# A change to a kernel

A Trainium2 kernel in Tile. Each change is traced through the code before it is run; then its result is given, and at the end why.

## The inputs

From the reference program:

~~~python
kernel_name = 'mk_decoder_preln_d2_seqx_r4_5f9f77'
~~~

The reference program's inputs, by name, type and shape:

~~~text
x: float32 [8, 112, 512]
ctx_2048: float32 [8, 375, 512]
mask_BxS2_ik0: int32 [8, 375]
mask_BxS2_bk0: bool [8, 375]
L0_attn_wq: float32 [512, 512]
L0_attn_bq: float32 [512]
L0_attn_wk: float32 [512, 512]
L0_attn_bk: float32 [512]
L0_attn_wv: float32 [512, 512]
L0_attn_bv: float32 [512]
L0_attn_wo: float32 [512, 512]
L0_attn_bo: float32 [512]
L0_xattn_Wq: float32 [512, 512]
L0_xattn_bq: float32 [512]
L0_xattn_Wk: float32 [512, 512]
L0_xattn_bk: float32 [512]
L0_xattn_Wv: float32 [512, 512]
L0_xattn_bv: float32 [512]
L0_xattn_Wo: float32 [512, 512]
L0_xattn_bo: float32 [512]
L0_xattn_ln_gamma: float32 [512]
L0_xattn_ln_beta: float32 [512]
L0_xattn_residual_scale: float32 []
L0_ffn_ln1_w: float32 [512]
L0_ffn_ln2_w: float32 [512]
L0_ffn_Wq: float32 [512, 4096]
L0_ffn_Wk: float32 [512, 512]
L0_ffn_Wv: float32 [512, 512]
L0_ffn_Wo: float32 [4096, 512]
L0_ffn_Wr: float32 [512, 32]
L0_ffn_expert_bias: float32 [32]
L0_ffn_Wg: float32 [32, 512, 256]
L0_ffn_Wu: float32 [32, 512, 256]
L0_ffn_Wd: float32 [32, 256, 512]
L0_ffn_Wsg: float32 [512, 256]
L0_ffn_Wsu: float32 [512, 256]
L0_ffn_Wsd: float32 [256, 512]
L1_attn_Wq: float32 [512, 512]
L1_attn_Wk: float32 [512, 512]
L1_attn_Wv: float32 [512, 512]
L1_attn_Wo: float32 [512, 512]
L1_attn_learnable_bias: float32 [32, 256]
L1_attn_softmax_offset: float32 [32]
L1_xattn_norm_w: float32 [512]
L1_xattn_wq: float32 [512, 512]
L1_xattn_wk: float32 [512, 512]
L1_xattn_wv: float32 [512, 512]
L1_xattn_wo: float32 [512, 512]
L1_xattn_wg: float32 [512, 512]
L1_ffn_w_gate: float32 [2048, 512]
L1_ffn_w_up: float32 [2048, 512]
L1_ffn_w_down: float32 [512, 2048]
~~~

## The kernel

This version passes the check below. Parts that the changes do not touch are left out, as marked.

~~~python
from contextlib import ExitStack, contextmanager
from functools import partial
from itertools import chain
import numpy as np
import concourse.bass as bass
import concourse.tile as tile
from concourse import mybir
from concourse._compat import with_exitstack
from concourse.masks import make_causal_mask, make_identity
FP = mybir.dt.float32
BF = mybir.dt.bfloat16
U8 = mybir.dt.uint8
# ... lines 13 to 17 left out
P = 128
B, S, D = 8, 112, 512
S2 = 375
NT = B * S
NTT = NT // P
HALF = NT // 2
HB = B // 2
KC = D // P
NKC = 3
KEYS = S2 // NKC
TAIL = 96
EARLY = S2 - TAIL
NEXP, NI, TOPK = 32, 256, 8
NBLK_MIN = NT * TOPK // P
NBLK = (NT * TOPK - NEXP) // P + NEXP
NWB = 6
NROWS = 4
SLOTS_MIN = 66
SLOTS = -(-NBLK // NWB) * NWB
# ... lines 37 to 40 left out
def decoder(ctx: ExitStack, tc: tile.TileContext, a, out: bass.AP):
# ... lines 42 to 58 left out
    V, A, G, T = (Engine(e) for e in (nc.vector, nc.scalar, nc.gpsimd, nc.tensor))
# ... lines 60 to 68 left out
    sm = ctx.enter_context(tc.tile_pool(name="sm", bufs=3))
    rowp = ctx.enter_context(tc.tile_pool(name="rowp", bufs=3))
    work = [None]
    ps = ctx.enter_context(tc.tile_pool(name="ps", bufs=2, space=PSUM))
    @contextmanager
    def phase(name, waits="pool"):
        with tc.tile_pool(name=name, bufs=1, reuse_waits=waits) as stay, tc.tile_pool(
            name=f"{name}w", bufs=2, reuse_waits=waits
        ) as w:
            work[0] = w
            yield stay
    bank = [ps.tile([P, 512], FP, tag=f"bank{i}", name=f"bank{i}", bufs=1) for i in range(8)]
    turns = {"mm": 0, "sc": 0, "tp": 0}
    def turn(what):
        turns[what] += 1
        return turns[what] % 2
# ... lines 85 to 97 left out
    def four_heads(lhs, rhs, m, n):
        for c in range(KC):
            for j in range(4):
                rows = slice(32 * j, 32 * j + 32)
# ... lines 102 to 153 left out
    def row_scales(src, root=rsqrt, terms=(ONCE,)):
# ... lines 155 to 160 left out
    def normed(dst, src, mvr, scale=None):
        V.tensor_scalar(dst, src, mvr[:, 0:1], mvr[:, 2:3] if scale is None else scale,
                        ALU.subtract, ALU.mult)
    def transpose_tile(hT, src, t, weight=None):
# ... lines 165 to 187 left out
        pp = mm_ps()
# ... lines 189 to 194 left out
    def project_T_all(dst, hT, w, bias=None):
# ... lines 196 to 210 left out
    def value_tile(rows, nh, dh, tag, chunks=1):
# ... lines 212 to 247 left out
        pp = mm_ps()
        matmul_k(pp, lambda k: hT[:, k, t * P : (t + 1) * P], lambda k: w[:, k, :], n)
        return pp
    def self_values(hT, w, b, va, nh, dh, bias=None):
        pp = mm_ps()
        matmul_k(pp[:S, :], lambda k: hT[:, k, b * S : (b + 1) * S], lambda k: w[:, k, :])
        src = pp[:S, :].rearrange("p (h e) -> p h e", e=dh)
# ... lines 255 to 260 left out
    def normed_exps(scores, scale, less, n):
        probs = []
# ... lines 263 to 293 left out
    def all_of(pieces):
        while True:
            try:
                next(pieces)
            except StopIteration as end:
                return end.value
    def l0_self_attention():
        wq, wk_, wv, wo = (load_w(a[n], n) for n in ("a0_wq", "a0_wk", "a0_wv", "a0_wo"))
        with phase("a0") as p0:
# ... lines 303 to 308 left out
            qT = p0.tile([P, KC, NT], FP, tag="qT", name="qT")
            kT = p0.tile([P, KC, NT], FP, tag="kT", name="kT")
            oT = p0.tile([P, KC, NT], FP, tag="oT", name="oT")
            def project(half):
                for dst, w, bias in ((qT, wq, bq0), (kT, wk_, bk0)):
                    for c in range(KC):
                        pp = project_T(hT, w, c, half)
                        A.activation(dst[:, c, half * HALF : (half + 1) * HALF], pp, AF.Identity,
                                     bias=bias[:, c : c + 1])
# ... lines 318 to 337 left out
            for b in range(B):
                tok = slice(b * S, (b + 1) * S)
                scores = four_heads(lambda c: qT[:, c, tok], lambda c: kT[:, c, tok], S, S)
                probs = normed_exps(scores, 32.0**-0.5, lambda j: causal4, S)
                va = values(b)
                next(beside)
                if waiting is not None:
                    averages_of(oT, *waiting)
                    finished[0] = b
                next(beside)
                waiting = b, va, probs
            averages_of(oT, *waiting)
# ... lines 350 to 388 left out
    def any_early():
        with tc.tile_pool(name="early", bufs=1) as tmp:
            return counted_early(tmp)
    def counted_early(tmp):
# ... lines 393 to 401 left out
        rows = tmp.tile([KEYS, 1], FP, tag="emr", name="emr")
# ... lines 403 to 405 left out
        pp = sc_ps()
# ... lines 407 to 437 left out
    def l0_cross_attention(early, y):
        wq, wk_, wv, wo = (load_w(a[n], n) for n in ("c0_wq", "c0_wk", "c0_wv", "c0_wo"))
        with phase("c0") as p0:
            qT = p0.tile([P, KC, NT], FP, tag="qT", name="qT")
# ... lines 442 to 471 left out
            oT = p0.tile([P, KC, NT], FP, tag="oT", name="oT")
            project_T_all(qT, hT, wq, bq1)
            hT = new_hT()
            def project_out(t, bank, root):
                pp = bank()
                matmul_k(pp, lambda k: oT[:, k, t * P : (t + 1) * P], lambda k: wo[:, k, :])
                d = work[0].tile([P, D], FP, tag="d", name="d")
# ... lines 479 to 489 left out
            LATE = 4
            def queries_by_head(b):
                qbd = work[0].tile([P, KC, 4, S], FP, tag="kbd", name="qbd", bufs=1)
                for c in range(KC):
                    block_diagonal(qbd[:, c], qT[:, c, b * S : (b + 1) * S], mask4, 4)
# ... lines 495 to 502 left out
            def finish(b, po):
                turn_outputs(oT, b, outputs(po), tp_ps())
            def from_last_keys(stay):
# ... lines 506 to 511 left out
                V.tensor_scalar_mul(bvs[TAIL:, :], bvs[TAIL:, :], float(EARLY))
# ... lines 513 to 518 left out
                for pT in pTs:
                    A.activation(pT[TAIL:].rearrange("p c q -> p (c q)"), far[TAIL:, :], AF.Exp)
                vas = [stay.tile([TAIL + 1, 16, 33], FP, tag=f"vat{i}", name=f"vat{i}")
                       for i in range(2)]
                for va in vas:
                    G.memset(va[:TAIL, :, 32:33], 1.0)
                    G.memset(va[TAIL:, :, 32:33], float(EARLY))
# ... lines 526 to 535 left out
                def average(b, va):
                    for j in range(4):
                        pT = pTs[4 * (b % 2) + j]
                        for c in range(KC):
                            h = 4 * c + j
                            T.matmul(po[h // 8][:S, h % 8 * 33 : h % 8 * 33 + 33], pT[:, c, :],
# ... lines 542 to 544 left out
                tiles = [early_tile(t) for t in range(LATE)]
                def go_on(t):
                    if 0 <= t < LATE:
                        next(tiles[t], None)
                with in_order():
                    for b in range(B):
                        scores = four_heads(lambda c: kT[:, c, b, :],
                                            lambda c: qT[:, c, b * S : (b + 1) * S], TAIL, S)
                        for j, sc in enumerate(scores):
                            pT = pTs[4 * (b % 2) + j][:TAIL]
                            V.tensor_scalar(pT, sc, -lim, lim, ALU.max, ALU.min)
                            A.activation(pT, pT, AF.Exp, bias=mbias[:, b : b + 1],
                                         scale=mscale[:, b : b + 1])
                        go_on(b - 5)
                        va = values(b)
                        if turning is not None:
                            turn_outputs(oT, *turning, tp_ps())
# ... lines 562 to 564 left out
                        if waiting is not None:
# ... lines 566 to 568 left out
                    turn_outputs(oT, *turning, tp_ps())
                    turning = average(*waiting)
                    go_on(LATE - 1)
                    go_on(LATE - 1)
                    turn_outputs(oT, *turning, tp_ps())
            def from_all_keys():
                mbias, mscale = mask_terms(a["c0_mask"], KEYS, B * NKC, "ma")
                for b in range(B):
# ... lines 577 to 581 left out
                    for c in range(KC):
                        pT = work[0].tile([KEYS, NKC, 4, S], FP, tag="pTx", name="pTx", bufs=1)
                        for kc in range(NKC):
                            i = b * NKC + kc
                            sc = sc_ps()
                            T.matmul(
# ... lines 588 to 592 left out
                            A.activation(e, e, AF.Exp, bias=mbias[:, i : i + 1],
                                         scale=mscale[:, i : i + 1])
                        if pending is not None:
# ... lines 596 to 599 left out
                for t in range(LATE):
# ... lines 601 to 603 left out
            late = [(all_of(project_out(t, mm_ps, rsqrt)), t) for t in range(LATE, NTT)]
        return hT, late
    def by_early(early, name, last_keys, all_keys):
        n = nc.values_load(early[0:1, 0:1], min_val=0, max_val=B * S2)
        outer = work[0]
        with tc.If(n < 1) as no_early:
            with tc.tile_pool(name=f"{name}s", bufs=1) as stay, tc.tile_pool(name=f"{name}t", bufs=2) as w:
                work[0] = w
                last_keys(stay)
        with no_early.Else():
            with tc.tile_pool(name=f"{name}a", bufs=2) as w:
                work[0] = w
                all_keys()
        work[0] = outer
    far_keys = tc.dram_tile([P, KC, B, TAIL], FP, name="far_keys")
    far_values = tc.dram_tile([TAIL, B, D], FP, name="far_values")
    def last_contexts(pool, half):
        cT = pool.tile([P, HB, KC, TAIL], FP, tag=f"cTk{half}", name=f"cTk{half}")
        for i in range(HB):
            nc.sync.dma_start(cT[:, i], a["ctxT"][half * HB + i][:, :, EARLY:])
# ... lines 624 to 636 left out
        pp = tp_ps()
# ... lines 638 to 643 left out
    def block_norm(y, t, root):
# ... lines 645 to 650 left out
        A.activation(y[t], x[t], AF.Identity, bias=shift, scale=mvr[:, 2:3])
        return xn
    def l0_block(yp, y, hT, late):
        weights = tc.dram_tile([NEXP * P, 3 * KC * NI], FP, name="weights")
        accs = [tc.dram_tile([NT + P, D], FP, name=f"acc{i}") for i in range(2)]
# ... lines 656 to 659 left out
    def rope_halves(dst, pp):
        src = pp.rearrange("p (b q) -> p b q", q=S)
        d = dst.rearrange("p (b q) -> p b q", q=S)
        V.tensor_tensor(d, src, cos0.unsqueeze(1).to_broadcast([P, HB, S]), ALU.mult)
        qs = work[0].tile([P, HB, S], FP, tag="qs", name="qs")
# ... lines 665 to 670 left out
    def l0_block_attention(y, hT, late, weights, prepare):
        wk_, wv = load_w(a["f0_wk"], "f0_wk"), load_w(a["f0_wv"], "f0_wv")
        with phase("f0", "tile") as p0:
            kT = p0.tile([P, 4, NT], FP, tag="kT", name="kT")
            def new_queries(hg):
                qT = p0.tile([P, 4, NT], FP, tag="qT", name="qT", bufs=2)
                return qT, load_w(a["f0_wq"][hg], "f0_wq")
            def project_queries(qT, wq, i):
                half, j = i // 4, i % 4
                rope_halves(qT[:, j, half * HALF : (half + 1) * HALF], project_T(hT, wq, j, half))
            qT, wq = new_queries(0)
            v = p0.tile([S, B, D], FP, tag="v", name="v")
            for half in range(2):
                for g in range(4):
                    rope_halves(kT[:, g, half * HALF : (half + 1) * HALF], project_T(hT, wk_, g, half))
                for j in range(4):
                    project_queries(qT, wq, 4 * half + j)
# ... lines 688 to 694 left out
            def probabilities(hg, qT, b):
                sc = sc_ps()
                tok = slice(b * S, (b + 1) * S)
                for j in range(4):
                    T.matmul(
                        sc[:S, j * S : (j + 1) * S], qT[:, j, tok], kT[:, hg // 2, tok],
                        start=True, stop=True,
                    )
                s = work[0].tile([S, 4, S], FP, tag="s", name="s", bufs=4)
# ... lines 704 to 717 left out
            def average(hg, oT, b, s):
# ... lines 719 to 721 left out
                T.matmul(
# ... lines 723 to 725 left out
                A.copy(
                    oT[:, :, b * S : (b + 1) * S], po[:, : 4 * S].rearrange("p (j q) -> p j q", j=4)
                )
            def project_out(oT, wo, t):
                V.tensor_tensor(y[t], y[t], project_rows(oT, wo, t), ALU.add)
            halves = [a[n].rearrange("e p k n -> (e p) (k n)") for n in ("e0_wg", "e0_wu", "e0_wd")]
            def gather_weights(step, s):
                r = slice(step * P // 2, (step + 1) * P // 2)
                nc.sync.dma_start(weights[step * P // 2 : step * P // 2 + 1, :: KC * NI], s[:1, 0, :3])
                for i, src in enumerate(halves):
                    nc.sync.dma_start(weights[r, i * KC * NI : (i + 1) * KC * NI], src[r, :])
            waiting, finished = [], []
            for hg in range(8):
                wo = load_w(a["f0_wo"][hg], "f0_wo")
                oT = p0.tile([P, 4, NT], FP, tag="oT", name="oT", bufs=2)
# ... lines 741 to 744 left out
                for b in range(B):
                    waiting.append((hg, oT, b, probabilities(hg, qT, b)))
# ... lines 747 to 751 left out
                    if b < NTT:
                        finished.append((oT, wo, b))
                    if len(finished) > LAG:
                        project_out(*finished.pop(0))
                qT = qT_next
# ... lines 757 to 760 left out
    def rmsnorm_rows_T(hT, rows, src, weight):
        for t in range(NTT):
            sq = sc_ps()
            c = sm.tile([P, 2], FP, tag="rms", name="rms", bufs=8)
            A.activation(sq, src[t], AF.Square, scale=D**-0.5, accum_out=c[:, 0:1])
# ... lines 766 to 768 left out
            nc.sync.dma_start(rows[t * P : (t + 1) * P, :D], xn)
            transpose_tile(hT, xn, t, weight)
    def expert_constants(pool, accs):
# ... lines 772 to 775 left out
        wgus = wp.tile([P, 2, KC, NI], FP, tag="w", name="wgus")
# ... lines 777 to 779 left out
        nc.sync.dma_start(wds, a["e0_wsd"])
        zero = normed_rows()
        G.memset(zero, 0.0)
        for acc in accs:
            nc.sync.dma_start(acc[NT:, :], zero)
# ... lines 785 to 790 stand in the diff
            wr, ebias, wgus, wds = constants
            def counted(name, rows, n, base, step, mult, dtype=FP, pool=None):
                c = (pool or sp).tile([rows, n], dtype, tag=name, name=name)
                G.iota(c, pattern=[[step, n]], base=base, channel_multiplier=mult,
                       allow_small_or_imprecise_dtypes=True)
# ... lines 796 to 798 left out
            G.iota(buffer, pattern=[[0, SLOTS // NWB], [1, NWB]], base=0, channel_multiplier=0,
                   allow_small_or_imprecise_dtypes=True)
            turn = sp.tile([P, SLOTS], FP, tag="turn", name="turn")
            G.iota(turn, pattern=[[1, SLOTS // NWB], [0, NWB]], base=0, channel_multiplier=0,
                   allow_small_or_imprecise_dtypes=True)
            steps = counted("steps", P, (SLOTS - SLOTS_MIN) // NWB, SLOTS_MIN, NWB, 0)
# ... lines 805 to 807 left out
            spare = counted("spare", P, 1, NT, 1, 1)
            ones = sp.tile([P, P], BF, tag="ones", name="ones")
            G.memset(ones, 1.0)
            before = sp.tile([P, P], BF, tag="before", name="before")
# ... lines 812 to 823 left out
                nc.sync.dma_start(accs[0][t * P : (t + 1) * P, :], y[t])
            lg = mm_ps()
            for t in range(NTT):
                matmul_k(lg[:, t * NEXP : (t + 1) * NEXP],
                         lambda k: hT[:, k, t * P : (t + 1) * P], lambda k: wr[:, k, :])
# ... lines 829 to 835 stand in the diff
                G.indirect_dma_start(
                    dst, None, table, bass.IndirectOffsetOnAxis(ap=index, axis=0),
                    bounds_check=bound, oob_is_err=False,
                )
            def load_rows(i):
                gather(rows[i % NROWS], hrows, row_in[:, i : i + 1])
            def load_weights(i):
                gather(wbuf[i % NWB].rearrange("p m n -> p (m n)"), weights, wrow[:, i : i + 1],
                       NEXP * P - 1)
            hs = sp.tile([P, 2, NT], FP, tag="hid", name="hid")
            rank, few = o_ps()
            names = rank
            def shared_matmuls():
                for ic in range(2):
                    for half in range(2):
# ... lines 851 to 853 left out
                        for m, pp in ((0, pg), (1, pu)):
                            for k in range(KC):
                                T.matmul(pp[:, :HALF], wgus[:, m, k, ns], hT[:, k, tok],
                                         start=(k == 0), stop=(k == KC - 1))
                                if m == 1 and k == KC - 1:
                                    products.append((hs[:, ic, tok], pg[:, :HALF], pu[:, :HALF]))
# ... lines 860 to 871 left out
            with in_order():
# ... lines 873 to 888 left out
                T.matmul(few[:NEXP, :1], earlier[:, NTT, :], ones[:, :1], start=True, stop=True)
                T.matmul(rank[:, : NTT * NEXP], before, chosen.rearrange("p t e -> p (t e)"),
                         start=True, stop=False)
                T.matmul(rank[:, : NTT * NEXP], ones,
# ... lines 893 to 903 left out
                T.matmul(few[:, :NEXP], nblks, before[:NEXP, :NEXP], start=True, stop=True)
                T.matmul(few[:NEXP, NEXP : NEXP + 1], upto, nblks[:, :1], start=True, stop=True)
                T.matmul(few[:, NEXP + 1 : NEXP + 2], nblks, ones[:NEXP, :1], start=True, stop=True)
# ... lines 907 to 910 left out
                longer = sm.tile([P, (SLOTS - SLOTS_MIN) // NWB], FP, tag="longer", name="longer")
# ... lines 912 to 914 left out
                V.tensor_scalar_add(quarter, quarter, float(SLOTS_MIN // NWB))
                block = sp.tile([P, SLOTS], FP, tag="block", name="block")
                V.scalar_tensor_tensor(block, buffer, quarter, turn, ALU.mult, ALU.add)
# ... lines 918 to 922 left out
                T.matmul(few[:, :SLOTS], ones[:NEXP, :], ended, start=True, stop=True)
# ... lines 924 to 936 left out
                same = sp.tile([P, SLOTS - NWB], FP, tag="same", name="same")
                V.tensor_tensor(same, owner[:, NWB:], owner[:, : SLOTS - NWB], ALU.is_equal)
                V.scalar_tensor_tensor(wrow[:, NWB:], same, float(NEXP * P), wrow[:, NWB:],
# ... lines 940 to 976 left out
                def add_names(t, atlow, athigh):
                    for k in range(TOPK):
                        T.matmul(names[:, :SLOTS], atlow[:, k, :], athigh[:, k, :],
# ... lines 980 to 1015 left out
                wbuf.append(act.tile([P, 3, KC * NI], FP, tag="hT", name="wbh"))
                for i in range(3, NWB - 1):
                    load_weights(i)
                for t in range(NTT):
                    o = work[0].tile([P, D], FP, tag="ob", name="os", bufs=3)
# ... lines 1021 to 1023 left out
            def turned(i):
                h = rows[i % NROWS]
                tp = tp_ps()
                for c in range(KC):
                    T.transpose(tp[:, c * P : (c + 1) * P], h[:, c * P : (c + 1) * P], ident)
                hbT = work[0].tile([P, KC, P], FP, tag="hbT", name="hbT", bufs=4)
# ... lines 1030 to 1034 left out
            def hidden(i, hbT):
                wgu = wbuf[i % NWB][:, :2].rearrange("p m (k n) -> p m k n", k=KC)
# ... lines 1037 to 1041 left out
                sg = work[0].tile([P, 2 * P], FP, tag="sg", name="sgb")
                A.activation(sg, gu[:, : 2 * P], AF.Silu)
                hid = work[0].tile([P, 2, P], FP, tag="hidb", name="hidb", bufs=3)
                V.tensor_tensor(hid.rearrange("p c q -> p (c q)"), sg, gu[:, 2 * P :], ALU.mult)
                pick = sm.tile([P, NEXP], FP, tag="pick", name="pick")
                V.scalar_tensor_tensor(pick, expert, owner[:, i : i + 1], rows[i % NROWS][:, D:],
# ... lines 1048 to 1051 left out
            def back(i, hid):
                wd = wbuf[i % NWB][:, 2].rearrange("p (k n) -> p k n", k=2)
                matmul_k(outs[i % 2], lambda k: hid[:, k, :], lambda k: wd[:, k, :], 2)
            def add_rows(i, w):
                o = work[0].tile([P, D], FP, tag="ob", name="ob", bufs=3)
                A.mul(o, outs[i % 2], w)
                G.indirect_dma_start(
                    accs[i % 2], bass.IndirectOffsetOnAxis(ap=row_out[:, i : i + 1], axis=0), o, None,
                    compute_op=ALU.add,
                )
            def run(lo, hi):
                ahead = [turned(i) for i in range(lo, min(lo + 2, hi))]
                previous = None
                for i in range(lo, hi):
                    now = hidden(*ahead.pop(0))
                    if i + 2 < hi:
                        ahead.append(turned(i + 2))
                    if previous is not None:
                        back(*previous[:2])
                    if i + NWB - 1 < hi:
                        load_weights(i + NWB - 1)
                    if i + NROWS < hi:
                        load_rows(i + NROWS)
                    if previous is not None:
# ... lines 1076 to 1086 left out
            def rest(lo):
                with tc.If(blocks > lo):
                    hi = lo + NWB
# ... lines 1090 to 1102 left out
            odd = yp.tile([P, NTT, D], FP, tag="y", name="odd")
            for t in range(NTT):
                nc.sync.dma_start(odd[:, t, :], accs[1][t * P : (t + 1) * P, :])
                V.tensor_tensor(x[t], x[t], odd[:, t, :], ALU.add)
            sort.close()
    def gated(dst, wg, wu, hT, halves=(0, 1)):
        for half in halves:
# ... lines 1110 to 1112 left out
            matmul_k(pu[:, :HALF], lambda k: wu[:, k, :], lambda k: hT[:, k, tok])
            sg = work[0].tile([P, HALF], FP, tag="sg", name="sg")
            A.activation(sg, pg[:, :HALF], AF.Silu)
            V.tensor_tensor(dst[:, tok], sg, pu[:, :HALF], ALU.mult)
    def l1_self_attention():
# ... lines 1118 to 1140 stand in the diff
                )
            off_in = p0.tile([S, 32], FP, tag="off_in", name="off_in")
            nc.sync.dma_start(off_in, a["a1_off"].partition_broadcast(S))
            off = p0.tile([S, 2, 4, KC], FP, tag="off", name="off")
            V.tensor_copy(off, off_in.rearrange("p (c j i) -> p i j c", c=KC, j=4))
# ... lines 1146 to 1148 left out
            V.tensor_reduce(parity, mask8.rearrange("p (j i) -> p i j", i=2), AX.X, ALU.add)
            vas = [[p0.tile([S, 16, 2, 16], FP, tag=f"va{n}{i}", name=f"va{n}{i}")
                    for i in range(2)] for n in range(2)]
            for va in vas:
                for i in range(2):
# ... lines 1154 to 1160 stand in the diff
                raw = work[0].tile([P, HALF], FP, tag="raw", name="raw")
                pp = bank()
                matmul_k(pp[:, :HALF], lambda k: w[:, k, c * P : (c + 1) * P],
                         lambda k: hT[:, k, half * HALF : (half + 1) * HALF])
                yield
                A.copy(raw, pp[:, :HALF])
                yield
                pr = bank()
                T.matmul(pr[:, :HALF], rot1, raw, start=True, stop=True)
                qc = work[0].tile([P, HB, S], FP, tag="qc", name="qc", bufs=1)
                G.tensor_tensor(
                    qc, raw.rearrange("p (b q) -> p b q", q=S),
# ... lines 1173 to 1175 left out
                qs = work[0].tile([P, HB, S], FP, tag="qs", name="qs", bufs=1)
# ... lines 1177 to 1184 left out
            def project_out(t):
                pp = one_mm_ps()
                matmul_k(pp, lambda k: oT[:, k, t * P : (t + 1) * P], lambda k: wo[:, k, :])
# ... lines 1188 to 1190 left out
            STEPS = 2 * B
            queries, scores, probs, minima, sinks, turned = {}, {}, {}, {}, {}, {}
            def mask_queries(n):
                b, i = divmod(n, 2)
                queries[n] = work[0].tile([P, KC, S], FP, tag=f"q{i}", name=f"q{i}", bufs=1)
                G.tensor_scalar(queries[n], qT[:, :, b * S : (b + 1) * S], parity[:, i : i + 1],
                                None, ALU.mult)
            def take_scores(n):
                b, q = n // 2, queries.pop(n)
                scores[n] = four_heads(lambda c: q[:, c, :],
                                       lambda c: kT[:, c, b * S : (b + 1) * S], S, S)
            def add_biases(n):
                probs[n] = []
                for j, sc in enumerate(scores.pop(n)):
                    s = work[0].tile([S, KC, S], FP, tag="st", name="st", bufs=11)
                    V.scalar_tensor_tensor(s, sc, -(16.0**-0.5), dist[:, 2 * j + n % 2 :: 8, :],
                                           ALU.mult, ALU.subtract)
                    probs[n].append(s)
            def find_minima(n):
                mn = sm.tile([S, 4, KC], FP, tag="mxs", name="mxs")
                for j, s in enumerate(probs[n]):
                    V.tensor_reduce(mn[:, j, :], s, AX.X, ALU.min)
                V.tensor_tensor(mn, mn, less_off[:, n % 2], ALU.min)
                sinks[n] = sm.tile([S, 4, KC], FP, tag="sink", name="sink")
                V.tensor_tensor(sinks[n], mn, off[:, n % 2], ALU.add)
                minima[n] = mn
            def step(pieces):
                if pieces is not None:
                    next(pieces, None)
            def exps(n, j):
                if not 0 <= n < STEPS:
                    return
                if j == 0:
                    A.activation(sinks[n], sinks[n], AF.Exp)
                s = probs[n][j]
                for c in range(KC):
                    A.activation(s[:, c, :], s[:, c, :], AF.Exp, bias=minima[n][:, j, c : c + 1],
                                 scale=-1.0)
            def divide(n):
                if not 0 <= n < STEPS:
                    return
                den = sm.tile([S, 4, KC], FP, tag="den", name="den")
                for j, s in enumerate(probs[n]):
# ... lines 1234 to 1237 left out
                for j, s in enumerate(probs[n]):
                    G.tensor_tensor(s, s, rec[:, j, :].unsqueeze(2).to_broadcast([S, KC, S]),
                                    ALU.mult)
            def turn_probs(n, j):
                if not 0 <= n < STEPS:
                    return
                tp, s = tp_ps(), probs[n][j]
                for c in range(KC):
                    T.transpose(tp[:S, c * S : (c + 1) * S], s[:, c, :], ident[:S, :S])
                pT = work[0].tile([S, KC, S], FP, tag="pT", name="pT", bufs=12)
                A.copy(pT, tp[:S, : 4 * S].rearrange("p (c q) -> p c q", c=KC))
                turned.setdefault(n // 2, []).append(pT)
# ... lines 1250 to 1259 left out
            def average(b):
                pTs, pv = turned.pop(b), tp_ps()
                for c in range(KC):
                    for i in range(2):
                        for j in range(4):
                            va = vas[b % 2][i][:, 4 * c + j].rearrange("p i e -> p (i e)")
                            T.matmul(pv[32 * j : 32 * j + 32, c * S : (c + 1) * S], va,
                                     pTs[4 * i + j][:, c, :], start=(i == 0), stop=(i == 1))
                yield
                A.copy(oT[:, :, b * S : (b + 1) * S],
                       pv[:, : KC * S].rearrange("p (c q) -> p c q", c=KC))
                yield
            chunks = [(dst, w, c) for dst, w in ((qT, wq), (kT, wk_)) for c in range(KC)]
# ... lines 1273 to 1287 left out
            with in_order():
                chunk = out = vals = far = None
                norms = [next_rows(t) for t in range(NTT)]
                take_scores(0)
                mask_queries(1)
                for n in range(STEPS + 4):
                    b, odd = divmod(n - 4, 2)
                    sums = average(b) if 0 <= b < B and not odd else None
# ... lines 1296 to 1309 stand in the diff
                        step(chunk)
                    step(out)
                    if n + 2 < STEPS:
                        mask_queries(n + 2)
                    done = [t for t in range(NTT) if b * S < (t + 1) * P <= (b + 1) * S]
                    out = project_out(done[0]) if done and odd and b >= 0 else None
                    step(out)
                    step(sums)
                    if n + 1 < STEPS:
                        take_scores(n + 1)
                    exps(n - 1, 2)
                    exps(n - 1, 3)
                    step(sums)
                    turn_probs(n - 2, 2)
                    chunk = project(*chunks[n + 1], 1, one_mm_ps) if n < 7 else None
                    step(chunk)
                    if n >= B and n < 2 * B:
                        cT = work[0].tile([P, KC, TAIL], FP, tag="cTv", name="cTv")
                        nc.sync.dma_start(cT, a["ctxT"][n - B][:, :, EARLY:])
                        far = last_values(n - B, cT, c1_wv)
                        step(far)
                        step(far)
                    turn_probs(n - 2, 3)
                    step(chunk)
                    if n < STEPS:
                        find_minima(n)
                    divide(n - 1)
                    for at, tiles in ((17, (0, 1, 2)), (18, (3, 4)), (19, (5,))):
                        for i in range(3):
                            for t in tiles:
                                if n == at + (i > 1):
                                    step(norms[t])
                step(out)
                for i in range(3):
                    for t in (5, 6):
                        step(norms[t])
        return next_hT[0]
    def l1_cross_attention(early, hT):
        wg, wq, wo = (load_w(a[n], n) for n in ("c1_wg", "c1_wq", "c1_wo"))
        with phase("c1", "tile") as p0:
# ... lines 1350 to 1352 left out
            qT = p0.tile([P, KC, NT], FP, tag="qT", name="qT")
# ... lines 1354 to 1361 left out
            oT = p0.tile([P, KC, NT], FP, tag="oT", name="oT")
            def queries(c, half):
                pp = mm_ps()
                matmul_k(pp[:, :HALF], lambda k: wq[:, k, c * P : (c + 1) * P],
                         lambda k: hT[:, k, half * HALF : (half + 1) * HALF])
                yield
                A.copy(qT[:, c, half * HALF : (half + 1) * HALF], pp[:, :HALF])
                yield
            def take_gate(t):
                pp = project_rows(hT, wg, t)
                yield
                A.activation(gate[t], pp, AF.Tanh, scale=0.5)
                yield
            def project_out(t):
                pp = project_rows(oT, wo, t)
                yield
                V.scalar_tensor_tensor(gate[t], gate[t], 1.0, pp, ALU.add, ALU.mult)
                V.scalar_tensor_tensor(x[t], gate[t], 0.5, x[t], ALU.mult, ALU.add)
# ... lines 1380 to 1386 stand in the diff
                V.tensor_copy(mbias, mask[:, b, lo:])
                some = sm.tile([P, 1], FP, tag="some", name="some")
                V.tensor_reduce(some, mbias, AX.X, ALU.max)
                V.tensor_scalar(mbias, mbias, -1.0, -NEG, ALU.add, ALU.mult)
                return mbias, some
            def finish(b, po, some):
# ... lines 1393 to 1396 left out
                attention_out(oT, b, po, 32, 16, rec)
            def from_last_keys(stay):
                masks, scores, probs, turned = {}, {}, {}, {}
                def take_scores(b):
                    scores[b] = four_heads(lambda c: qT[:, c, b * S : (b + 1) * S],
                                           lambda c: kT[:, c, b, :], S, TAIL)
                def find_minima(b):
                    less = masks[b][0][:S].unsqueeze(1).to_broadcast([S, KC, TAIL])
                    mn = sm.tile([S, 4, KC], FP, tag="mxs", name="mxs")
                    probs[b] = []
                    for sc in scores.pop(b):
                        s = work[0].tile([S, KC, TAIL], FP, tag="st", name="st", bufs=9)
                        V.scalar_tensor_tensor(s, sc, -(32.0**-0.5), less, ALU.mult, ALU.subtract)
                        probs[b].append(s)
# ... lines 1411 to 1422 stand in the diff
                        V.tensor_reduce(den[:, j, :], s, AX.X, ALU.add)
                    rec = sm.tile([S, 4, KC], FP, tag="rec4", name="rec4")
                    V.reciprocal(rec, den)
                    for j, s in enumerate(probs[b]):
                        G.tensor_tensor(s, s, rec[:, j, :].unsqueeze(2).to_broadcast([S, KC, TAIL]),
                                        ALU.mult)
                def turn(b, js):
                    for j in js if b >= 0 else ():
                        turned.setdefault(b, []).append(turned_probs(probs[b][j], TAIL))
                def average(b):
                    pv, pTs = tp_ps(), turned.pop(b)
                    for c in range(KC):
                        for j in range(4):
                            h = 4 * c + j
                            T.matmul(
                                pv[32 * j : 32 * j + 32, c * S : (c + 1) * S],
                                va[:, b, 32 * h : 32 * h + 32], pTs[j][:, c, :],
                                start=True, stop=True,
                            )
                    A.mul(oT[:, :, b * S : (b + 1) * S],
                          pv[:, : KC * S].rearrange("p (c q) -> p c q", c=KC), masks[b][1])
# ... lines 1444 to 1479 stand in the diff
                for b in range(B):
                    tok = slice(b * S, (b + 1) * S)
                    kT, cT = context_keys(b, wk_, None)
                    va = context_values(cT, wv, None)
                    mbias, some = mask_of(b, 0, "mbias")
                    po = o_ps()
                    def probabilities(c):
                        s = work[0].tile([S, 4, S2], FP, tag="sx", name="sx", bufs=1)
                        for j in range(4):
                            rows = slice(32 * j, 32 * j + 32)
                            sc = sc_ps()
                            T.matmul(
                                sc[:S, :S2], qT[rows, c, tok], kT[rows, c, :], start=True, stop=True
# ... lines 1493 to 1500 left out
                    def average(c, s):
                        pT = work[0].tile([KEYS, NKC, 4, S], FP, tag="pTx", name="pTx", bufs=1)
                        for kc in range(NKC):
                            tp = tp_ps()
                            for j in range(4):
                                T.transpose(
# ... lines 1507 to 1514 left out
                for t in range(LATE):
                    all_of(project_out(t))
            by_early(early, "c1", from_last_keys, from_all_keys)
            for t in range(LATE, NTT):
                all_of(project_out(t))
    def l1_feed_forward():
        with phase("f1") as p0:
            hT = new_hT()
            layernorm_T(hT)
            h = p0.tile([P, 16, NT], FP, tag="hid", name="hid")
# ... lines 1525 to 1538 left out
    with tc.tile_pool(name="y", bufs=1) as yp:
# ... lines 1540 to 1549 left out
def _cols(v):
    return v.reshape(KC, P).T
def _rope(exponents):
    inv = np.float32(1.0) / np.power(np.float32(10000.0), exponents)
    ang = np.arange(S, dtype=np.float32)[:, None] * inv[None, :]
    return np.cos(ang).astype(np.float32).T, np.sin(ang).astype(np.float32).T
# ... lines 1556 to 1570 left out
def _layout(i):
    a = {}
    a["x"] = i["x"].reshape(NT, D)
# ... lines 1574 to 1584 left out
    for n in ("wq", "wk", "wv", "wo"):
        a[f"a0_{n}"] = _pack(i[f"L0_attn_{n}"].T)
    a["a0_bv"], a["a0_bo"] = i["L0_attn_bv"].reshape(1, D), i["L0_attn_bo"].reshape(1, D)
    for n, src in (("wq", "Wq"), ("wk", "Wk"), ("wv", "Wv"), ("wo", "Wo")):
        a[f"c0_{n}"] = _pack(i[f"L0_xattn_{src}"].T)
        a[f"a1_{n}"] = _pack(i[f"L1_attn_{src}"].T)
# ... lines 1591 to 1594 left out
    a["c0_mask"] = i["mask_BxS2_ik0"].reshape(B * NKC, KEYS).T
# ... lines 1596 to 1601 left out
    for n, src in (("wg", "Wg"), ("wu", "Wu"), ("wd", "Wd")):
# ... lines 1603 to 1608 left out
    for n in ("wq", "wk", "wv", "wo", "wg"):
        a[f"c1_{n}"] = _pack(i[f"L1_xattn_{n}"].T)
    a["c1_mask"] = i["mask_BxS2_bk0"].reshape(1, B * S2)
    for n, src in (("wg", "w_gate"), ("wu", "w_up")):
        a[f"f1_{n}"] = np.stack([_pack(w.T) for w in np.split(i[f"L1_ffn_{src}"], 4, axis=0)])
    a["f1_wd"] = np.stack([_pack(w.T) for w in np.split(i["L1_ffn_w_down"], 4, axis=1)])
    return a
def kernel(**inputs):
# ... lines 1617 to 1625 left out
    out = nc.dram_tensor("out_0", (NT, D), FP, kind="ExternalOutput").ap()
# ... lines 1627 to 1630 left out
~~~

## The check

Each version is built for the chip and then run in the instruction-level simulator with its race detector on. The run must end, and the outputs must be finite and agree with the reference within bounds. A version can fail by a data race, a semaphore race, a deadlock, NaN or inf, wrong values, a read of memory that it has not written, or a refusal by the build. The simulator fills memory that was never written with NaN and refuses most reads of bytes that still belong to an earlier tile. Tile gives a tile its slot at its first write; tiles of one tag take their slots in the order in which the code first writes them, while other ready work may be reordered; a deadlock over slots is found when the kernel is built.

## Change 1, to the kernel above

~~~diff
--- before.py
+++ after.py
@@ -785,6 +785,7 @@
         return wr, ebias, wgus, wds
     def l0_block_experts(yp, y, weights, accs, constants):
         with phase("e0") as p0:
+            wbuf = [p0.tile([P, 3, KC * NI], FP, tag=f"wb{i}", name=f"wb{i}") for i in range(NWB - 2)]
             sort = ExitStack()
             sp = sort.enter_context(tc.tile_pool(name="sort", bufs=1))
             hrows = tc.dram_tile([NT, D + NEXP], FP, name="hrows")
@@ -829,7 +830,6 @@
             def per_token(name, dtype=FP):
                 return sp.tile([P, NTT, NEXP], dtype, tag=name, name=name)
             row_in = p0.tile([P, SLOTS], I32, tag="row_in", name="row_in")
-            wbuf = [p0.tile([P, 3, KC * NI], FP, tag=f"wb{i}", name=f"wb{i}") for i in range(NWB - 2)]
             wbuf.append(yp.tile([P, 3, KC * NI], FP, tag="y", name="wby"))
             rows = [p0.tile([P, D + NEXP], FP, tag=f"hrow{i}", name=f"hrow{i}") for i in range(NROWS)]
             def gather(dst, table, index, bound=None):
@@ -1118,23 +1118,27 @@
         wq, wk_, wv, wo, c1_wv = (
             load_w(a[n], n) for n in ("a1_wq", "a1_wk", "a1_wv", "a1_wo", "c1_wv")
         )
-        with phase("a1") as p0:
+        with phase("a1", "tile") as p0:
+            qT = p0.tile([P, KC, NT], FP, tag="qT", name="qT")
+            rows = p0.tile([S, 32, S], FP, tag="oT", name="rows")
+            dist = p0.tile([S, 32, S], FP, tag="dist", name="dist")
             flip = p0.tile([S, S], FP, tag="flip", name="flip")
             G.memset(flip, 0.0)
             G.affine_select(
                 out=flip, in_=flip, compare_op=ALU.not_equal, fill=1.0, base=1 - S,
                 pattern=[[1, S]], channel_multiplier=1,
             )
-            dist = p0.tile([S, 32, S], FP, tag="dist", name="dist")
             src = a["a1_bias"]
+            for i in range(4):
+                nc.sync.dma_start(
+                    rows[:, 8 * i : 8 * i + 8],
+                    bass.AP(src.tensor, src.offset + 8 * i * (2 * S - 1),
+                            [[1, S], [2 * S - 1, 8], [1, S]])
+                )
             for i in range(8):
-                rows = work[0].tile([P, 4, S], FP, tag="raw", name="rows")[:S]
-                nc.sync.dma_start(
-                    rows, bass.AP(src.tensor, src.offset + 4 * i * (2 * S - 1),
-                                  [[1, S], [2 * S - 1, 4], [1, S]])
-                )
                 pp = sc_ps()
-                T.matmul(pp[:S, : 4 * S], flip, rows.rearrange("p h k -> p (h k)"),
+                T.matmul(pp[:S, : 4 * S], flip,
+                         rows[:, 4 * i : 4 * i + 4, :].rearrange("p h k -> p (h k)"),
                          start=True, stop=True)
                 V.tensor_copy(
                     dist[:, 4 * i : 4 * i + 4, :].rearrange("p h k -> p (h k)"), pp[:S, : 4 * S]
@@ -1154,7 +1158,6 @@
                     G.memset(va[i][:, :, 1 - i, :], 0.0)
             hT = new_hT()
             layernorm_T(hT)
-            qT = p0.tile([P, KC, NT], FP, tag="qT", name="qT")
             kT = p0.tile([P, KC, NT], FP, tag="kT", name="kT")
             oT = p0.tile([P, KC, NT], FP, tag="oT", name="oT")
             def project(dst, w, c, half, bank=mm_ps):
@@ -1296,14 +1299,14 @@
                     if n < STEPS:
                         add_biases(n)
                         if not odd:
-                            step(vals)
                             vals = values(n // 2)
                         step(vals)
                     elif n == STEPS:
-                        step(vals)
                         next_hT[0] = new_hT()
                     exps(n - 1, 0)
                     exps(n - 1, 1)
+                    if odd and n < STEPS:
+                        step(vals)
                     turn_probs(n - 2, 0)
                     turn_probs(n - 2, 1)
                     for _ in range(3):
@@ -1380,7 +1383,8 @@
                 yield
             for c in range(KC):
                 all_of(queries(c, 0))
-            all_of(queries(0, 1))
+            for c in range(2):
+                all_of(queries(c, 1))
             LATE = 5
             def mask_of(b, lo, tag):
                 mbias = work[0].tile([P, S2 - lo], FP, tag=tag, name=tag, bufs=2 if lo else 1)
@@ -1411,12 +1415,10 @@
                     for j, s in enumerate(probs[b]):
                         V.tensor_reduce(mn[:, j, :], s, AX.X, ALU.min)
                     return mn
-                def exps(b, j, mn):
-                    if mn is not None:
-                        s = probs[b][j]
-                        for c in range(KC):
-                            A.activation(s[:, c, :], s[:, c, :], AF.Exp, bias=mn[:, j, c : c + 1],
-                                         scale=-1.0)
+                def exps(b, j):
+                    for c in range(KC) if b < B else ():
+                        s = probs[b][j][:, c, :]
+                        A.activation(s, s, AF.Exp, bias=minima[b][:, j, c : c + 1], scale=-1.0)
                 def divide(b):
                     den = sm.tile([S, 4, KC], FP, tag="den", name="den")
                     for j, s in enumerate(probs[b]):
@@ -1444,36 +1446,37 @@
                 masks[0] = mask_of(0, EARLY, "mbt")
                 with in_order():
                     take_scores(0)
+                    minima = [find_minima(0)]
                     other = iter(())
                     for b in range(B + 1):
                         gates = take_gate(b) if b < NTT else iter(())
+                        if b + 1 < B:
+                            take_scores(b + 1)
+                            masks[b + 1] = mask_of(b + 1, EARLY, "mbt")
                         next(gates, None)
-                        mn = find_minima(b) if b < B else None
+                        exps(b, 0)
+                        exps(b, 1)
+                        turn(b - 1, (0, 1))
+                        exps(b, 2)
+                        turn(b - 1, (2, 3))
+                        exps(b, 3)
+                        if b + 1 < B:
+                            minima.append(find_minima(b + 1))
                         next(other, None)
-                        if b + 1 < B:
-                            masks[b + 1] = mask_of(b + 1, EARLY, "mbt")
-                        exps(b, 0, mn)
-                        turn(b - 1, (0, 1))
-                        exps(b, 1, mn)
-                        turn(b - 1, (2, 3))
-                        exps(b, 2, mn)
-                        exps(b, 3, mn)
                         if b > 0:
                             average(b - 1)
-                        if b + 1 < B:
-                            take_scores(b + 1)
                         next(gates, None)
                         other = iter(())
-                        if b < 3:
-                            other = queries(b + 1, 1)
-                        elif b - 3 < LATE:
+                        if b < 2:
+                            other = queries(b + 2, 1)
+                        elif 0 <= b - 3 < LATE:
                             other = project_out(b - 3)
                         next(other, None)
                         if b < B:
                             divide(b)
             def from_all_keys():
                 wk_, wv = load_w(a["c1_wk"], "c1_wk"), load_w(a["c1_wv"], "c1_wv")
-                for c in range(1, KC):
+                for c in range(2, KC):
                     all_of(queries(c, 1))
                 for t in range(NTT):
                     all_of(take_gate(t))
~~~

### Trace

1. The hunks in diff order.
- e0: the `wbuf` list of four `wb{i}` tiles in `p0` is created before `sort` opens. Its tags and shapes are unchanged.
- a1 head: the phase takes waits `"tile"`. `qT` is created first. `rows` becomes one `[S, 32, S]` tile under tag `oT`, filled by four DMAs. Eight flip matmuls read slices of it, and the work tag `raw` loses its `rows` use.
- a1, after `layernorm_T(hT)`: the old `qT` creation goes.
- a1 loop: the third `step(vals)` moves from the next even trip to the odd trip.
- c1 prelude: `queries(1, 1)` also runs before the split.
- c1 `exps`: takes no `mn` and reads the list `minima`.
- c1 loop: scores, mask and minima of `b + 1` are emitted during trip `b`, and `other` is rescheduled. The `from_all_keys` loop starts at 2.

2. e0. Does anything use `wbuf` between the old and new places, or does `wbuf.append(yp.tile(... tag="y"...))` now land in another index? The list has NWB - 2 = 4 entries, then `wby` is index 4 and `wbh` index 5, as before. The slot comes at first write, and the writers are the `load_weights` gathers. `p0` was already open before `sort`, so pool nesting is unchanged. The index map `wbuf[i % NWB]` is identical.

3. a1 waits. `phase("a1", "tile")` lets a new tile wait only for old tiles under its bytes. Could the early `rows` DMA overwrite an e0 weight buffer still being read by a matmul, or a buffer still being gathered into? The argument selects a granularity of waiting and does not remove the wait. `f0` and `c1` use the same value, and `c1` follows a phase with many engines. Tile's own code behind the argument is not printed, so a small risk stays with it.

4. a1 `rows`, sizes. `rows` takes 32·112·4 = 14336 bytes per partition, and `oT` is `[P, KC, NT]`, 4·896·4 = 14336 bytes. The shared tag does not grow. The old `rows` in `raw` took 4·112·4 = 1792 bytes, and `raw` `[P, HALF]` takes 448·4 = 1792, so that tag keeps its size.

5. a1 `rows`, contents. The DMA for i writes heads 8i..8i+7 from `src.offset + 8 * i * (2 * S - 1)` with steps [1,112],[223,8],[1,112]. For i = 0 this covers heads 0 to 7, for i = 3 heads 24 to 31. The farthest element inside a head is 111 + 111 = 222, below 223. Old trip i read head 4i at 4i·223, and the new slice `rows[:, 4*i : 4*i+4, :]` holds the same heads. The destination's partition dimension is dim 0, and the later dims step within the row, which agrees with what the Trainium skill's DMA page asks of an SBUF side. Overlapping source rows are only reads. Descriptors: 112·8 = 896 runs in all, far below the 65,535 per engine.

6. a1 matmul. `flip` is [112,112] and the moving operand [112, 448]. Both start at partition 0, and the output `pp[:S, :448]` fits one bank of 512 fp32. All 112 partitions of `rows` are written before the read, and `sc_ps` is followed by its own `V.tensor_copy` each trip.

7. a1 slot cycle. Tag `oT` has bufs=1. Can `oT` wait for `rows` for ever? `rows` is last read by the flip matmul of i = 7, before `oT` is created. The first printed write to `oT` is `A.copy(oT[...])` in `average`, reached at n = 4. None of the flip matmuls depends on `oT`, so the release comes first. `dist` holds the result in its own tag. `qT` is first written by `project`, whose tag has one user, so its earlier creation reads nothing unwritten.

8. a1 `values`. Old steps for batch m: n = 2m, 2m + 1, 2m + 2. New: 2m, 2m + 1, and again at 2m + 1 after the two `exps`. That is three steps in each case. For n = 0, `divmod(-4, 2)` gives odd 0, and for n = 1 `divmod(-3, 2)` gives odd 1, so `odd` is n's parity even below 4. The last batch, m = 7, gets n = 14, 15, 15, and dropping the step at n = 16 loses nothing.

9. Could the earlier third piece overwrite `vas[m % 2]` before `average(m - 2)` reads it? `average(m - 2)` is created at n = 2m and its matmuls are emitted at the first `step(sums)` of that trip. The third piece now comes at n = 2m + 1, after them. The consumer `average(m)` is at n = 2m + 4. Middle trip m = 3: average(1) at n = 6, the third piece at n = 7, average(3) at n = 10.

10. Could it disturb a PSUM bank? The body of `values` is left out. Between pieces 2 and 3 now stand only `exps`, which touch SBUF, so any bank the generator holds is held for less time. `chunk` has been stepped twice (matmul, then copy to `raw`) and is not stepped again until after this point, so no product of it waits in a bank there.

11. c1 queries. Which columns does `take_scores` need? HALF = 448 = 4·112, so batches 0 to 3 need half 0, and batch 4 needs half 1 of all four c. c = 0, 1 are done up front. `queries(2, 1)` starts at the end of trip 0 and its copy is in trip 1. `queries(3, 1)` starts at the end of trip 1 and is copied in trip 2. `take_scores(4)` is at the start of trip 3. The copy is ahead of the read by one trip. The all-keys branch does `range(2, KC)`, which with 0 and 1 completes the set.

12. c1 scores. `take_scores(b + 1)` now comes before `exps(b)`. Do the score banks still hold scores of b? `find_minima(b)` moved them into `st` in trip b - 1, or before the loop for b = 0. Between `take_scores(b + 1)` and `find_minima(b + 1)` the printed users are mm banks (gates, other) and `tp_ps` (`average`; the body of `turned_probs` is left out, and it was already called beside live scores of the next batch only in neighbouring trips). Its name and the a1 twin use `tp_ps`. The pattern of a1, `take_scores(n + 1)` followed by `turn_probs(n - 2, 2)`, shows that transposes and averages coexist with pending four-head scores.

13. c1 slots. `st` has 9 buffers. `find_minima(b + 1)` creates tiles 4b+4 to 4b+7, which reuse those of 4b-5 to 4b-2: `probs[b-2][3]` and `probs[b-1][0..2]`. Their last readers, `turn(b - 1, (0, 1))` and `(2, 3)`, are emitted earlier in trip b. b = 3: tiles 16 to 19 reuse 7 to 10, and `turn(2, ...)` precedes. `find_minima` stands after `turn`.

14. c1 small tiles. `mxs` has 3 slots with at most b and b + 1 live. `mbt` has 2: mask b + 1 takes the slot of b - 1, last read in `find_minima(b - 1)`. `some` has 3: b + 1 takes the slot of b - 2, read by `average(b - 2)` in trip b - 1. `masks[b + 1]` is set before `find_minima(b + 1)` reads it. `minima` gets indices 0 to 7. At b = 8 `exps` loops over `()`, and `turn(7, ...)` and `average(7)` remain.

15. c1 mm banks. At most one `gates` and one `other` hold a bank. Trip 1: gates takes one, `queries(2, 1)` holds the other and is copied, gates is read, `queries(3, 1)` takes the freed one. Is the alternation broken at trip 2, where no `other` is made? Trip 3's gates then takes the next bank, both being free, and `project_out(0)` the other. `project_out(4)` starts at trip 7 and ends at trip 8. It needs tokens up to 639, batch 5, and average(6) is done by then. Gate t is finished in trip t, ahead of `project_out(t)` in trip t + 3.

16. Weighing. No step leads to a fault. The riskiest new access is the reuse of `st` slots by the earlier `find_minima(b + 1)`, closed by `turn(b - 1, (2, 3))` standing above it. Next is `take_scores(4)`, closed by `other = queries(b + 2, 1)` for b < 2. What remains is the unprinted machinery of `"tile"` waits and the body of `values`. The forecast is that this version passes.

Verdict before the run: it passes the check (chance of passing: 88 in 100).

### Result

The version passed the check. It also gave the right result on a Trainium2 chip.

## Why change 1 passed

A near version read memory that it had not written, or went out of bounds:

~~~text
RuntimeError: Attempt to read data for sbuf tensor qT_13485 (id: 1999) accessed memory that's potentially conflicting with
  - oT_11338 (line 1162, id: 1700)
~~~

From that version to this one:

~~~diff
--- before.py
+++ after.py
@@ -1384,5 +1384,6 @@
             for c in range(KC):
                 all_of(queries(c, 0))
-            all_of(queries(0, 1))
+            for c in range(2):
+                all_of(queries(c, 1))
             LATE = 5
             def mask_of(b, lo, tag):
@@ -1467,7 +1468,7 @@
                         next(gates, None)
                         other = iter(())
-                        if b < 3:
-                            other = queries(b + 1, 1)
-                        elif b - 3 < LATE:
+                        if b < 2:
+                            other = queries(b + 2, 1)
+                        elif 0 <= b - 3 < LATE:
                             other = project_out(b - 3)
                         next(other, None)
@@ -1476,5 +1477,5 @@
             def from_all_keys():
                 wk_, wv = load_w(a["c1_wk"], "c1_wk"), load_w(a["c1_wv"], "c1_wv")
-                for c in range(1, KC):
+                for c in range(2, KC):
                     all_of(queries(c, 1))
                 for t in range(NTT):
~~~

It holds on one ordering in `c1`. The change moves `take_scores(b + 1)` to the start of trip b, ahead of `next(other, None)`. Batch 4 is the first to need columns from HALF = 448 on, so trip 3 reads `qT[:, c, 448:560]` for all four c at its start. The copy that fills those columns is the second piece of `queries(c, 1)`.

In the near version c = 0 is done before the loop, and `other = queries(b + 1, 1)` starts c = 1, 2, 3 at the ends of trips 0, 1, 2. The copy of c = 3 then comes at `next(other, None)` in trip 3, below `take_scores(4)`. Its message fits exactly: the read of `qT` finds bytes last owned by an `oT`, which is likely the `oT` of `l1_self_attention`.

Here `for c in range(2)` does c = 0 and 1 up front, and `other = queries(b + 2, 1)` starts c = 2 and 3 in trips 0 and 1. The last copy falls in trip 2, one trip before the read. The rule comes from the message and the task's own statement: the simulator refuses most reads of bytes that still belong to an earlier tile. Before the change, `take_scores(b + 1)` stood below `next(other, None)` in its trip, which protected the slower schedule.

The trace in hindsight. The forecast was right. Step 11 decided it: it found that batch 4 needs half 1 of all four c, and placed the copy of c = 3 in trip 2, before `take_scores(4)`. Two steps contain slips that do not change the forecast. Step 12 lists `other` and `average` between `take_scores(b + 1)` and `find_minima(b + 1)`. In the new loop both `next(other, None)` and `average(b - 1)` stand after `find_minima(b + 1)`, and only `mask_of`, `next(gates, None)`, `exps` and `turn` stand between. Step 13 gives `turn(b - 1, ...)` in trip b as the last reader of all four reused tiles, but `probs[b-2][3]` is last read by `turn(b - 2, (2, 3))` in trip b - 1, which is earlier still. The recount agrees for 14336 and 1792 bytes, 896 runs, tiles 16 to 19 over 7 to 10, the three steps of `values`, and token 639 in batch 5. Steps 10 and 12 rested partly on left-out lines: the body of `values` and the banks of `turned_probs`; step 3 rested partly on Tile's own code for the "tile" waits. Step 15 also assumed the bank use of `project_rows`. The pass settles those doubts for the simulator, and the separate chip run gave the right result.

To carry over. When a software-pipelined loop moves a read of the next batch ahead of a generator step, find the first trip whose read needs the generator's last piece, and check that this piece's copy is emitted before it.
